# Two-layer latent transformer block with context cross-attention and MLPs

A Trainium2 kernel in Tile, and a series of changes to it. Each change is traced through the code, then its result is given.

The first layer runs two cross-attentions over 16 units (two attentions, four head groups, two batch halves): `prod` builds folded keys and values for one unit while `consume` runs `logits`, `turn` and `attend` for the unit before it, and an MLP and the projections for the second layer follow. `merge` interleaves these generators at trace time by fractional positions. Most matmuls split each operand into a float32r high and low part and add three products with `mm3`. The second layer loads stacked operands back from DRAM and pipelines `maxima(it + 1)`, `weighted(it)` and `finish(it - 1)`, and a last MLP writes the output. The framework derives all semaphores from tile accesses, and a slot passes to a later tile only after every access to the earlier one.

## The inputs

The reference program's inputs, by name, type and shape:

~~~text
x: float32 [8, 256, 256]
ctx_2048: float32 [8, 64, 256]
mask_BxS2_ik0: int32 [8, 64]
L0_xattn_ln1_scale: float32 [256]
L0_xattn_ln1_offset: float32 [256]
L0_xattn_wq1: float32 [256, 2048]
L0_xattn_bq1: float32 [2048]
L0_xattn_wk1: float32 [256, 2048]
L0_xattn_bk1: float32 [2048]
L0_xattn_wv1: float32 [256, 2048]
L0_xattn_bv1: float32 [2048]
L0_xattn_wo1: float32 [2048, 256]
L0_xattn_bo1: float32 [256]
L0_xattn_bias_k1: float32 [1, 1, 16, 128]
L0_xattn_bias_v1: float32 [1, 1, 16, 128]
L0_xattn_ln2_scale: float32 [256]
L0_xattn_ln2_offset: float32 [256]
L0_xattn_wq2: float32 [256, 2048]
L0_xattn_bq2: float32 [2048]
L0_xattn_wk2: float32 [256, 2048]
L0_xattn_bk2: float32 [2048]
L0_xattn_wv2: float32 [256, 2048]
L0_xattn_bv2: float32 [2048]
L0_xattn_wo2: float32 [2048, 256]
L0_xattn_bo2: float32 [256]
L0_xattn_bias_k2: float32 [1, 1, 16, 128]
L0_xattn_bias_v2: float32 [1, 1, 16, 128]
L0_xattn_ln_mlp_scale: float32 [256]
L0_xattn_ln_mlp_offset: float32 [256]
L0_xattn_w_fc1: float32 [256, 1024]
L0_xattn_b_fc1: float32 [1024]
L0_xattn_w_fc2: float32 [1024, 256]
L0_xattn_b_fc2: float32 [256]
L1_xattn_q_w: float32 [256, 256]
L1_xattn_q_b: float32 [256]
L1_xattn_kv_w: float32 [256, 512]
L1_xattn_kv_b: float32 [512]
L1_xattn_out_w: float32 [256, 256]
L1_xattn_out_b: float32 [256]
L1_xattn_postnorm_w: float32 [256]
L1_xattn_mlp_w1: float32 [256, 1024]
L1_xattn_mlp_b1: float32 [1024]
L1_xattn_mlp_w2: float32 [1024, 256]
L1_xattn_mlp_b2: float32 [256]
~~~

## The kernel

This version passes the check below.

~~~python
from contextlib import ExitStack
import concourse.bass as bass
from concourse import mybir
from concourse.masks import make_identity
from concourse._compat import with_exitstack
F32 = mybir.dt.float32
FR = mybir.dt.float32r
I32 = mybir.dt.int32
AF = mybir.ActivationFunctionType
ALU = mybir.AluOpType
AX = mybir.AxisListType
PSUM = bass.MemoryType.PSUM
P = 128
B, S, D, T = 8, 256, 256, 64
H, DH, F = 16, 128, 1024
NT = B * S // P
HG = 4
NG = H // HG
KV = T + 1
GW = HG * KV
NH, DL = 16, 16
NP = NH // 2
NK = T + S
QS1 = DH ** -0.5
QS2 = 1.0 / DL
BIG = float(2.0 ** 100)
_VEC = {}
_n = 0
for _nm, _w in (
    ("ln1s", 2), ("ln1o", 2), ("ln2s", 2), ("ln2o", 2), ("lnms", 2), ("lnmo", 2),
    ("bk1", 16), ("bv1", 16), ("bkey1", 16), ("bk2", 16), ("bv2", 16), ("bkey2", 16),
    ("bfc1", 8), ("qb", 2), ("kb", 2), ("pw", 2), ("mb1", 8),
):
    _VEC[_nm] = (_n, _w)
    _n += _w
NV = _n
_ROW = {n: i for i, n in enumerate(("bo1", "bo2", "bfc2", "vb", "ob", "mb2"))}
NR = len(_ROW)
def merge(*threads):
    order = sorted((a + (b - a) * (k + 0.5) / n, i) for i, (_, n, a, b) in enumerate(threads) for k in range(n))
    for _, i in order:
        next(threads[i][0], None)
    for g, *_ in threads:
        for _ in g:
            pass
@with_exitstack
def block_kernel(ctx: ExitStack, tc, A, out):
    nc = tc.nc
    V, SC, G, PE = nc.vector, nc.scalar, nc.gpsimd, nc.tensor
    cp = ctx.enter_context(tc.tile_pool(name="cp", bufs=1))
    sp = ctx.enter_context(tc.tile_pool(name="sp", bufs=4))
    dp = ctx.enter_context(tc.tile_pool(name="dp", bufs=1, space=bass.MemoryType.DRAM))
    ident = cp.tile([P, P], F32, name="ident")
    vec = cp.tile([P, NV], F32, name="vec")
    rows = cp.tile([P, NR, D], F32, name="rows")
    expo = cp.tile([P, 1], F32, name="expo")
    xs = [cp.tile([P, 2, D], F32, name=f"x{b}") for b in range(B)]
    def vc(name, i):
        o, w = _VEC[name]
        return vec[:, o + i:o + i + 1]
    def vs(name):
        o, w = _VEC[name]
        return vec[:, o:o + w]
    def rw(name, n=None):
        r = rows[:, _ROW[name], :]
        return r if n is None else r.unsqueeze(1).to_broadcast([P, n, D])
    def mv(eng, dst, src):
        eng.dma_start(out=dst.bitcast(F32) if dst.dtype == FR else dst,
                      in_=src.bitcast(F32) if src.dtype == FR else src)
    def split(hi, lo, src, eng_hi=None, eng_lo=None):
        (eng_hi or V).tensor_copy(hi, src)
        (eng_lo or V).tensor_tensor(lo, src, hi, ALU.subtract)
    def mm3(ps, lh, ll, rh, rl, first, last, **kw):
        PE.matmul(ps, lh, rh, start=first, stop=False, **kw)
        PE.matmul(ps, lh, rl, start=False, stop=False, **kw)
        PE.matmul(ps, ll, rh, start=False, stop=last, **kw)
    def rsqrt(r, n):
        r2 = sp.tile([P, n], F32, name=f"rsq{n}")
        G.tensor_tensor(r2, r, expo.to_broadcast([P, n]) if n > 1 else expo, ALU.pow)
        return r2
    def mlp_weights(i, wp, rp, tag, bufs):
        NF = F // P
        w1 = wp.tile([P, 2, 2, F], FR, name=f"w1_{i}", bufs=1)
        w2 = wp.tile([P, 2, NF, D], FR, name=f"w2_{i}", bufs=1)
        def gen():
            for k in range(2):
                r = rp.tile([P, F], F32, name="w1r", tag=tag, bufs=bufs)
                nc.sync.dma_start(out=r, in_=A[f"fc1_{i}"][k * P:(k + 1) * P, :])
                split(w1[:, 0, k], w1[:, 1, k], r, eng_lo=G)
                yield
            for k in range(2):
                r = rp.tile([P, NF // 2, D], F32, name="w2r", tag=tag, bufs=bufs)
                nc.sync.dma_start(out=r, in_=A[f"fc2_{i}"][k * F // 2:(k + 1) * F // 2, :].rearrange("(f p) d -> p f d", p=P))
                fs = slice(k * NF // 2, (k + 1) * NF // 2)
                split(w2[:, 0, fs], w2[:, 1, fs], r)
                yield
        return gen(), w1, w2
    def mlp(hT, w1, w2, func, bvec, gp, t1, t2, finish):
        NF = F // P
        h2 = [t2(), t2()]
        gts = {}
        def second(f):
            g = gts.pop(f)
            for q in range(2):
                qs = slice(q * P, (q + 1) * P)
                mm3(h2[q][:, :D], g[:, 0, qs], g[:, 1, qs], w2[:, 0, f], w2[:, 1, f], f == 0, f == NF - 1)
        for f in range(NF):
            ps = t1()
            fs = slice(f * P, (f + 1) * P)
            for k in range(2):
                mm3(ps[:, :S], w1[:, 0, k, fs], w1[:, 1, k, fs], hT[:, 0, k], hT[:, 1, k], k == 0, k == 1)
            ge = gp.tile([P, S], F32, name="ge", bufs=2)
            SC.activation(ge, ps[:, :S], func, bias=vc(bvec, f))
            gts[f] = gp.tile([P, 2, S], FR, name="gT", bufs=4)
            split(gts[f][:, 0], gts[f][:, 1], ge, eng_lo=G)
            if f >= 2:
                second(f - 2)
            yield
        second(NF - 2)
        second(NF - 1)
        finish(h2)
    qkd = [dp.tile([2, 2, P, 2 * S], FR, name=f"qkd{b}") for b in range(B)]
    vld = [dp.tile([P, 2 * NH * 32], F32, name=f"vld{b}") for b in range(B)]
    kcd = dp.tile([2, 51, NP, B * T], FR, name="kcd")
    cqd = dp.tile([3, NP * S], FR, name="cqd")
    ckd = dp.tile([2, NP * S], FR, name="ckd")
    vcd = dp.tile([B * T, NH * 32], F32, name="vcd")
    with ExitStack() as es:
        pool = lambda name, bufs=1, **kw: es.enter_context(tc.tile_pool(name=name, bufs=bufs, **kw))
        xa = pool("xa")
        hp = pool("hp", 8)
        lp = pool("lp", 2)
        ca = pool("ca", 2)
        ps_ = pool("ps", 2, space=PSUM)
        pes = ExitStack()
        pr = pes.enter_context(tc.tile_pool(name="pr", bufs=2))
        pj = lambda: ps_.tile([P, 512], F32, name="pjt", tag="pj", bufs=3)
        ctxT = xa.tile([P, 2, 2, B * T], FR, name="ctxT")
        sel = xa.tile([16, B], FR, name="sel")
        bkh = {i: xa.tile([P, 2, H], FR, name=f"bkh{i}") for i in (1, 2)}
        cb = {i: xa.tile([HG, 2, NG], F32, name=f"cb{i}") for i in (1, 2)}
        kb = {i: xa.tile([HG, 2, NG], FR, name=f"kb{i}") for i in (1, 2)}
        W = {}
        def gload(i, g):
            fs = slice(g * HG * DH, (g + 1) * HG * DH)
            wkr = pr.tile([P, 2, HG * DH], F32, name="wkr", tag="raw")
            nc.sync.dma_start(out=wkr, in_=A[f"wk{i}"][:, fs].rearrange("(k p) f -> p k f", p=P))
            wqr = pr.tile([P, HG, D], F32, name="wqr", tag="raw")
            nc.scalar.dma_start(out=wqr, in_=A[f"wqT{i}"][fs, :].rearrange("(h p) d -> p h d", p=P))
            bqb = pr.tile([P, HG * DH], F32, name="bqb", bufs=1)
            nc.sync.dma_start(out=bqb, in_=A[f"bq{i}"][:, fs].to_broadcast([P, HG * DH]))
            W[i, g] = {"wkr": wkr, "wqr": wqr, "bqb": bqb}
        def gsplit(i, g):
            w = W[i, g]
            wk = pr.tile([P, 2, 2 * HG * DH], FR, name="wk", bufs=1)
            split(wk[:, 0], wk[:, 1], w["wkr"].rearrange("p a b -> p (a b)"), eng_lo=G)
            w["wk"] = wk.rearrange("p l (k f) -> p l k f", k=2)
            yield
            wq = pr.tile([P, 2, HG * D], FR, name="wq", bufs=1)
            split(wq[:, 0], wq[:, 1], w["wqr"].rearrange("p a b -> p (a b)"), eng_lo=G)
            w["wq"] = wq.rearrange("p l (h d) -> p l h d", h=HG)
            yield
            z = pr.tile([P, 2, HG], F32, name="z")
            for k in range(2):
                zt = pr.tile([P, HG, DH], F32, name="zt", tag="t2", bufs=1)
                G.tensor_tensor(zt.rearrange("p h f -> p (h f)"), w["wkr"][:, k], w["bqb"], ALU.mult)
                V.tensor_reduce(z[:, k], zt, AX.X, ALU.add)
            zs = pr.tile([P, 2, 2, HG], FR, name="zs")
            split(zs[:, 0], zs[:, 1], z)
            fs = slice(g * HG * DH, (g + 1) * HG * DH)
            w["wvr"] = pr.tile([P, 2, HG * DH], F32, name="wvr", tag="raw")
            nc.scalar.dma_start(out=w["wvr"], in_=A[f"wv{i}"][:, fs].rearrange("(k p) f -> p k f", p=P))
            yield
            rp = pj()
            for k in range(2):
                mm3(rp[:HG], zs[:, 0, k], zs[:, 1, k], ctxT[:, 0, k], ctxT[:, 1, k], k == 0, k == 1)
            rf = pr.tile([HG, B * T], F32, name="rf", tag="t2", bufs=1)
            V.tensor_scalar(rf, rp[:HG], QS1, cb[i][:, 0, g:g + 1], ALU.mult, ALU.add)
            rs = pr.tile([HG, 2, B, KV], FR, name="rs", bufs=1)
            split(rs[:, 0, :, 0:T], rs[:, 1, :, 0:T], rf.rearrange("h (b t) -> h b t", t=T))
            for a in range(2):
                V.tensor_copy(rs[:, a, :, T], kb[i][:, a, g:g + 1].to_broadcast([HG, B]))
            w["br"] = ca.tile([2 * B, HG, KV], FR, name="br")
            for h in range(HG):
                mv(nc.sync, w["br"][:, h, :], rs[h:h + 1].rearrange("o a b t -> o (a b) t"))
            yield
        def gvalues(i, g):
            w = W[i, g]
            fs = slice(g * HG * DH, (g + 1) * HG * DH)
            w["wo"] = pr.tile([P, HG, D], F32, name="wo", tag="wo")
            nc.sync.dma_start(out=w["wo"], in_=A[f"wo{i}"][fs, :].rearrange("(h p) d -> p h d", p=P))
            wv = pr.tile([P, 2, 2 * HG * DH], FR, name="wv", bufs=1)
            split(wv[:, 0], wv[:, 1], w["wvr"].rearrange("p a b -> p (a b)"), eng_lo=G)
            w["wv"] = wv.rearrange("p l (k f) -> p l k f", k=2)
            yield
        units = [(i, g, bh) for i in (1, 2) for g in range(NG) for bh in range(2)]
        UD = {}
        LD = {}
        def prod(U):
            i, g, bh = units[U]
            w = W[i, g]
            ts = slice(bh * 4 * T, (bh + 1) * 4 * T)
            u = UD[U] = {"gt": ca.tile([P, 2, 2, 4, HG, KV], FR, name="gt", tag="gt"), "vw": {}}
            gt = u["gt"]
            for j in range(HG):
                h = g * HG + j
                f = slice(j * DH, (j + 1) * DH)
                kps = pj()
                for k in range(2):
                    mm3(kps[:, :4 * T], w["wk"][:, 0, k, f], w["wk"][:, 1, k, f],
                        ctxT[:, 0, k, ts], ctxT[:, 1, k, ts], k == 0, k == 1)
                kh = pr.tile([P, 2, 4, KV], FR, name="kh")
                kv = kps[:, :4 * T].rearrange("p (b t) -> p b t", t=T)
                SC.activation(kh[:, 0, :, 0:T], kv, AF.Identity, bias=vc(f"bk{i}", h))
                V.scalar_tensor_tensor(kh[:, 1, :, 0:T], kv, vc(f"bk{i}", h), kh[:, 0, :, 0:T],
                                       ALU.add, ALU.subtract)
                for a in range(2):
                    G.tensor_copy(kh[:, a, :, T:KV].rearrange("p b o -> p (b o)"),
                                  bkh[i][:, a, h:h + 1].to_broadcast([P, 4]))
                yield
                khf = kh.rearrange("p l b t -> p l (b t)")
                for m in range(2):
                    gps = pj()
                    ms = slice(m * P, (m + 1) * P)
                    mm3(gps[:, :GW], w["wq"][:, 0, j, ms], w["wq"][:, 1, j, ms], khf[:, 0], khf[:, 1], True, True)
                    gv = gps[:, :GW].rearrange("p (b t) -> p b t", t=KV)
                    SC.activation(gt[:, 0, m, :, j, :], gv, AF.Copy, scale=QS1)
                    V.scalar_tensor_tensor(gt[:, 1, m, :, j, :], gv, QS1, gt[:, 0, m, :, j, :],
                                           ALU.mult, ALU.subtract)
                yield
            for pr_ in range(HG // 2):
                vhs = []
                for j in (2 * pr_, 2 * pr_ + 1):
                    f = slice(j * DH, (j + 1) * DH)
                    vps = pj()
                    for k in range(2):
                        mm3(vps[:, :4 * T], w["wv"][:, 0, k, f], w["wv"][:, 1, k, f],
                            ctxT[:, 0, k, ts], ctxT[:, 1, k, ts], k == 0, k == 1)
                    vh = pr.tile([P, 4 * T], F32, name="vh", bufs=3)
                    SC.activation(vh, vps[:, :4 * T], AF.Identity, bias=vc(f"bv{i}", g * HG + j))
                    vhs.append(vh)
                    yield
                for b2 in range(2):
                    wps = pj()
                    for c in range(2):
                        for jj in range(2):
                            PE.matmul(wps[jj * T:(jj + 1) * T, c * D:(c + 1) * D],
                                      vhs[jj][:, (2 * b2 + c) * T:(2 * b2 + c + 1) * T],
                                      w["wo"][:, 2 * pr_ + jj, :], start=True, stop=True)
                    vw = u["vw"][pr_, b2] = ca.tile([P, 2, 2, D], FR, name="vw", tag="vw", bufs=6)
                    dst = vw.rearrange("p l b d -> p l (b d)")
                    SC.copy(dst[:, 0], wps)
                    V.tensor_tensor(dst[:, 1], wps, dst[:, 0], ALU.subtract)
                    yield
            if bh == 0:
                L = LD[i]
                if g == 0:
                    L["bvm"] = pr.tile([P, H, H], F32, name="bvm", bufs=1)
                    nc.sync.dma_start(out=L["bvm"], in_=A[f"bvm{i}"])
                    L["vwb"] = pr.tile([H, D], F32, name="vwb", bufs=1)
                vb = pj()
                for j in range(HG):
                    PE.matmul(vb[:H, :D], L["bvm"][:, g * HG + j, :], w["wo"][:, j, :], start=(j == 0), stop=(j == HG - 1))
                if g == 0:
                    V.tensor_copy(L["vwb"], vb[:H, :D])
                else:
                    V.tensor_tensor(L["vwb"], L["vwb"], vb[:H, :D], ALU.add)
                if g == NG - 1:
                    L["vwbs"] = ca.tile([H, 2, D], FR, name="vwbs", bufs=1)
                    split(L["vwbs"][:, 0], L["vwbs"][:, 1], L["vwb"])
        def logits(s):
            i, g, bh = units[s["U"]]
            b, bb, q = s["b"], s["b"] % 4, s["q"]
            hT, gt = hTs[i, b], UD[s["U"]]["gt"]
            qs = slice(q * P, (q + 1) * P)
            lg = ps_.tile([P, 512], F32, name="lg", tag="lg", bufs=2)
            for m in range(2):
                mm3(lg[:, :GW], hT[:, 0, m, qs], hT[:, 1, m, qs],
                    gt[:, 0, m, bb].rearrange("p h t -> p (h t)"),
                    gt[:, 1, m, bb].rearrange("p h t -> p (h t)"), m == 0, False)
            PE.matmul(lg[:, :GW], sel[:, b:b + 1].to_broadcast([16, P]), W[i, g]["br"].rearrange("p h t -> p (h t)"), start=False, stop=True)
            lv = lg[:, :GW].rearrange("p (h t) -> p h t", t=KV)
            nm = sp.tile([P, HG], F32, name="nm")
            V.tensor_reduce(nm, lv, AX.X, ALU.max, negate=True)
            e = s["e"] = ca.tile([P, HG, KV], F32, name="e", bufs=3)
            sm = sp.tile([P, HG], F32, name="sm")
            for j in range(HG):
                SC.activation(e[:, j], lv[:, j], AF.Exp, bias=nm[:, j:j + 1], accum_out=sm[:, j:j + 1])
            rc = sp.tile([P, HG], F32, name="rc")
            V.reciprocal(rc, sm)
            pt = s["p"] = ca.tile([P, HG, T], F32, name="p")
            G.tensor_tensor(pt, e[:, :, 0:T], rc.unsqueeze(2).to_broadcast([P, HG, T]), ALU.mult)
            G.tensor_tensor(LD[i]["pb"][:, b, q, g * HG:(g + 1) * HG], e[:, :, T], rc, ALU.mult)
        def turn(s):
            i, g, bh = units[s["U"]]
            tp = ps_.tile([P, 512], F32, name="tp", bufs=1)
            for pr_ in range(2):
                PE.transpose(tp[:, pr_ * P:(pr_ + 1) * P],
                             s["p"][:, 2 * pr_:2 * pr_ + 2].rearrange("p h t -> p (h t)"), ident)
            pT = s["pT"] = ca.tile([P, 2, 2 * P], FR, name="pT")
            SC.copy(pT[:, 0], tp[:, :2 * P])
            V.tensor_tensor(pT[:, 1], tp[:, :2 * P], pT[:, 0], ALU.subtract)
            if g == NG - 1:
                PE.transpose(tp[:H, 2 * P:3 * P], LD[i]["pb"][:, s["b"], s["q"], :], ident)
                pbT = s["pbT"] = ca.tile([H, 2, P], FR, name="pbT", bufs=2)
                SC.copy(pbT[:, 0], tp[:H, 2 * P:3 * P])
                V.tensor_tensor(pbT[:, 1], tp[:H, 2 * P:3 * P], pbT[:, 0], ALU.subtract)
        def attend(s):
            i, g, bh = units[s["U"]]
            b, bb, q = s["b"], s["b"] % 4, s["q"]
            last = g == NG - 1
            vw, pT = UD[s["U"]]["vw"], s["pT"]
            av = ps_.tile([P, 512], F32, name="av", tag="av", bufs=2)
            for pr_ in range(2):
                c = slice(pr_ * P, (pr_ + 1) * P)
                v = vw[pr_, bb // 2]
                mm3(av[:, :D], pT[:, 0, c], pT[:, 1, c], v[:, 0, bb % 2], v[:, 1, bb % 2],
                    pr_ == 0, pr_ == 1 and not last)
            if last:
                vb, pbT = LD[i]["vwbs"], s["pbT"]
                mm3(av[:, :D], pbT[:, 0], pbT[:, 1], vb[:, 0], vb[:, 1], False, True)
            V.tensor_tensor(xs[b][:, q], xs[b][:, q], av[:, :D], ALU.add)
        pend = []
        def consume(U):
            i, g, bh = units[U]
            if g == 0 and bh == 0:
                LD[i]["pb"] = ca.tile([P, B, 2, H], F32, name="pb")
            for bb in range(4):
                for q in range(2):
                    s = {"U": U, "b": 4 * bh + bb, "q": q}
                    logits(s)
                    pend.append(s)
                    yield
                    if len(pend) > 1:
                        turn(pend[-2])
                    yield
                    if len(pend) > 2:
                        attend(pend.pop(0))
                    yield
        hTs = {}
        def transposed(src, scale=None, offset=None):
            ps = pj().rearrange("p (k s) -> p k s", k=2)
            for q in range(2):
                for k in range(2):
                    PE.transpose(ps[:, k, q * P:(q + 1) * P], src[:, q, k * P:(k + 1) * P], ident)
            hT = hp.tile([P, 2, 2, S], FR, name="hT")
            if scale is None:
                SC.copy(hT[:, 0], ps)
                V.tensor_tensor(hT[:, 1], ps, hT[:, 0], ALU.subtract)
            else:
                full = lp.tile([P, 2, S], F32, name="tfull")
                for k in range(2):
                    SC.activation(full[:, k], ps[:, k], AF.Identity, scale=vc(scale, k), bias=vc(offset, k))
                    SC.activation(hT[:, 0, k], ps[:, k], AF.Identity, scale=vc(scale, k), bias=vc(offset, k))
                V.tensor_tensor(hT[:, 1], full, hT[:, 0], ALU.subtract)
            return hT
        def layernorm(n, b, scale, offset, row):
            x = xs[b]
            st = sp.tile([P, 2, 6], F32, name="st")
            mom = sp.tile([P, 2, 2], F32, name="mom")
            for q in range(2):
                V.bn_stats(st[:, q], x[:, q])
                V.bn_aggr(mom[:, q], st[:, q])
            r = sp.tile([P, 2], F32, name="var")
            V.tensor_scalar(r, mom[:, :, 1], 1e-5, None, ALU.add)
            r = rsqrt(r, 2)
            y = lp.tile([P, 2, D], F32, name="xn")
            for q in range(2):
                V.tensor_scalar(y[:, q], x[:, q], mom[:, q, 0:1], r[:, q:q + 1], ALU.subtract, ALU.mult)
            G.tensor_tensor(x, x, rw(row, 2), ALU.add)
            yield
            hTs[n, b] = transposed(y, scale, offset)
            yield
        def norms(n, bs):
            scale, offset, row = {1: ("ln1s", "ln1o", "bo1"), 2: ("ln2s", "ln2o", "bo2"), 3: ("lnms", "lnmo", "bfc2")}[n]
            for b in bs:
                yield from layernorm(n, b, scale, offset, row)
        craw = pr.tile([P, 2, B * T], F32, name="craw", tag="wo")
        nc.scalar.dma_start(out=craw, in_=A["ctxT"].rearrange("(k p) n -> p k n", p=P))
        gload(1, 0)
        nc.scalar.dma_start(out=vec, in_=A["vecs"])
        for b in range(B):
            (nc.sync if b % 2 else nc.scalar).dma_start(out=xs[b], in_=A["x"][b * S:(b + 1) * S, :].rearrange("(q p) d -> p q d", p=P))
        nc.scalar.dma_start(out=rows, in_=A["rows"].unsqueeze(0).to_broadcast([P, NR, D]))
        make_identity(nc, ident)
        V.memset(expo, -0.5)
        split(ctxT[:, 0], ctxT[:, 1], craw)
        t0 = ca.tile([P, 2 * 4 * 2 * GW], F32, name="t0", tag="gt")
        self_ = t0[:16, 0:B]
        V.memset(self_, 0.0)
        for base in (0, -B):
            G.affine_select(out=self_, in_=self_, pattern=[[-1, B]], compare_op=ALU.not_equal,
                            fill=1.0, base=base, channel_multiplier=1)
        V.tensor_copy(sel, self_)
        for i in (1, 2):
            LD[i] = {}
            split(bkh[i][:, 0], bkh[i][:, 1], vs(f"bkey{i}"))
            o = B * P
            hv = t0[:HG, o:o + 3 * NG * DH].rearrange("j (a g f) -> j a g f", a=3, g=NG)
            nc.sync.dma_start(out=hv, in_=A[f"hv{i}"].rearrange("a (g j) f -> j a g f", j=HG))
            o += 3 * NG * DH
            tmp = t0[:HG, o:o + NG * DH].rearrange("j (g f) -> j g f", g=NG)
            for a in range(2):
                V.tensor_tensor(tmp, hv[:, 0], hv[:, 1 + a], ALU.mult)
                V.tensor_reduce(cb[i][:, a], tmp, AX.X, ALU.add)
            V.tensor_scalar(cb[i], cb[i], QS1, None, ALU.mult)
            split(kb[i][:, 0], kb[i][:, 1], cb[i][:, 1])
        merge((gsplit(1, 0), 4, 0.0, 0.3), (norms(1, range(4)), 8, 0.3, 1.0))
        merge((gvalues(1, 0), 1, 0.0, 0.1), (prod(0), 16, 0.0, 1.0))
        nu = len(units)
        for U, (i, g, bh) in enumerate(units):
            th = [(consume(U), 24, 0.0, 1.0)]
            nxt = None if U + 2 >= nu else units[U + 2][:2]
            if bh == 0:
                if nxt:
                    gload(*nxt)
                    th.append((gsplit(*nxt), 4, 0.5, 1.0))
            elif U + 1 < nu:
                th.append((gvalues(*units[U + 1][:2]), 1, 0.0, 0.1))
            if U + 1 < nu:
                th.append((prod(U + 1), 16, 0.0, 1.0))
            if U in (0, 8):
                th.append((norms(i, range(4, 8)), 8, 0.0, 0.9))
            if (g, bh) == (NG - 1, 1):
                th.append((norms(i + 1, range(4)), 8, 0.3, 1.0))
            if U == nu - 1:
                pes.close()
                m0 = es.enter_context(tc.tile_pool(name="m0", bufs=2))
                wg, w1, w2 = mlp_weights(0, m0, m0, "raw", 2)
                th.append((wg, 4, 0.0, 0.3))
            merge(*th)
        while pend:
            if len(pend) == 1 or "pT" not in pend[-1]:
                turn(pend[-1])
            attend(pend.pop(0))
        LW = ca.tile([P, 3, 2, 2, D], FR, name="LW", tag="gt")
        for n, nm in enumerate(("qw", "kw", "vw")):
            r = m0.tile([P, 2, D], F32, name="wraw", tag="raw")
            nc.sync.dma_start(out=r, in_=A[nm].rearrange("(k p) d -> p k d", p=P))
            if nm == "qw":
                V.tensor_scalar(r, r, QS2, None, ALU.mult)
            split(LW[:, n, 0], LW[:, n, 1], r, eng_lo=G)
        qbs = xa.tile([P, 2], F32, name="qbs")
        V.tensor_scalar(qbs, vs("qb"), QS2, None, ALU.mult)
        def context():
            con = m0.tile([1, B * T], I32, name="mi", tag="raw")
            nc.sync.dma_start(out=con, in_=A["mask"].rearrange("b t -> (b t)").unsqueeze(0))
            mr = m0.tile([1, B * T], FR, name="mr", bufs=1)
            cst = ca.tile([1, 2, NP * S], FR, name="cst", tag="gt")
            V.memset(cst[:, 0].bitcast(F32), 1.0)
            V.memset(cst[:, 1].bitcast(F32), 0.0)
            mv(nc.sync, cqd[0:1], cst[:, 0])
            mv(nc.sync, cqd[1:3].unsqueeze(0), cst[:, 1:2].to_broadcast([1, 2, NP * S]))
            neg = ca.tile([1, 1024], FR, name="neg", tag="vw", bufs=6)
            V.memset(neg.bitcast(F32), -1.0)
            mv(nc.sync, ckd.rearrange("r (k f) -> (r k) f", f=1024).unsqueeze(0), neg.unsqueeze(1).to_broadcast([1, 4, 1024]))
            mf = m0.tile([1, B * T], F32, name="mf", tag="raw")
            V.tensor_copy(mf, con)
            V.tensor_scalar(mr, mf, 0.0, -BIG, ALU.is_equal, ALU.mult)
            for j in range(2):
                mv(nc.sync, kcd[j, 48:49], mr.unsqueeze(1).to_broadcast([1, NP, B * T]))
                mv(nc.sync, kcd[j, 49:51].rearrange("r (k p) f -> (r k) (p f)", p=2).unsqueeze(0),
                   neg.unsqueeze(1).to_broadcast([1, 8, 1024]))
            for m in range(2):
                kcf = ca.tile([P, 2, B * T], FR, name="kcf", tag="vw", bufs=6)
                ps = pj()
                ms = slice(m * P, (m + 1) * P)
                for k in range(2):
                    mm3(ps, LW[:, 1, 0, k, ms], LW[:, 1, 1, k, ms], ctxT[:, 0, k], ctxT[:, 1, k], k == 0, k == 1)
                SC.activation(kcf[:, 0], ps, AF.Identity, bias=vc("kb", m))
                V.scalar_tensor_tensor(kcf[:, 1], ps, vc("kb", m), kcf[:, 0], ALU.add, ALU.subtract)
                for j in range(2):
                    for a, c in ((0, 0), (0, 1), (1, 2)):
                        mv(nc.sync, kcd[j, 16 * c:16 * c + 16, m::2].rearrange("d pm f -> (d pm) f"),
                           kcf[64 * j:64 * j + 64, a])
                yield
            for c in range(4):
                v32 = ca.tile([P, 2, NH, 32], F32, name="v32", tag="vw", bufs=6)
                vpart(v32[:, 0], ctxT, slice(c * P, (c + 1) * P))
                nc.sync.dma_start(out=vcd[c * P:(c + 1) * P], in_=v32[:, 0].rearrange("p h d -> p (h d)"))
                yield
        def vpart(dst, xT, cs):
            ps = pj()
            for k in range(2):
                mm3(ps[:, :D], xT[:, 0, k, cs], xT[:, 1, k, cs], LW[:, 2, 0, k], LW[:, 2, 1, k], k == 0, k == 1)
            G.memset(dst[:, :, DL:], 1.0)
            V.tensor_tensor(dst[:, :, 0:DL], ps[:, :D].rearrange("p (h d) -> p h d", d=DL),
                            rw("vb").rearrange("p (h d) -> p h d", d=DL), ALU.add)
        def project(b):
            xT = transposed(xs[b])
            for x, bias in enumerate((qbs, vs("kb"))):
                s = ca.tile([P, 2, 2, S], FR, name="sqk", tag="vw", bufs=6)
                for m in range(2):
                    ms = slice(m * P, (m + 1) * P)
                    ps = pj()
                    for k in range(2):
                        mm3(ps[:, :S], LW[:, x, 0, k, ms], LW[:, x, 1, k, ms], xT[:, 0, k], xT[:, 1, k], k == 0, k == 1)
                    SC.activation(s[:, 0, m], ps[:, :S], AF.Identity, bias=bias[:, m:m + 1])
                    V.scalar_tensor_tensor(s[:, 1, m], ps[:, :S], bias[:, m:m + 1], s[:, 0, m], ALU.add, ALU.subtract)
                    yield
                mv(nc.sync, qkd[b][:, x].rearrange("a p f -> p a f"), s.rearrange("p a m f -> p a (m f)"))
            v32 = ca.tile([P, 2, NH, 32], F32, name="v32", tag="vw", bufs=6)
            for c in range(2):
                vpart(v32[:, c], xT, slice(c * P, (c + 1) * P))
                yield
            nc.sync.dma_start(out=vld[b], in_=v32.rearrange("p c h d -> p (c h d)"))
        def fin0(b):
            def f(h2):
                for q in range(2):
                    V.tensor_tensor(xs[b][:, q], xs[b][:, q], h2[q][:, :D], ALU.add)
            return f
        t2 = [lambda: ps_.tile([P, 512], F32, name="h2", tag="av", bufs=2),
              lambda: ps_.tile([P, 512], F32, name="h2", tag="lg", bufs=2)]
        for b in range(B + 1):
            th = []
            if b < B:
                th.append((mlp(hTs[3, b], w1, w2, AF.Gelu, "bfc1", m0, pj, t2[b % 2], fin0(b)), 9, 0.0, 1.0))
            if b == 0:
                th.append((norms(3, range(4, 8)), 8, 0.0, 1.0))
            if b == 1:
                th.append((context(), 6, 0.0, 1.0))
            if b > 0:
                th.append((project(b - 1), 6, 0.1, 1.0))
            merge(*th)
    c0 = ctx.enter_context(tc.tile_pool(name="c0", bufs=1))
    les = ExitStack()
    c1 = les.enter_context(tc.tile_pool(name="c1", bufs=1))
    wk = les.enter_context(tc.tile_pool(name="wk", bufs=2))
    ps_ = les.enter_context(tc.tile_pool(name="pl", bufs=2, space=PSUM))
    lps = lambda: ps_.tile([P, 512], F32, name="l1ps", tag="l1ps", bufs=2)
    NB, NQ = 2, 3
    qst = [c1.tile([P, NP, S], FR, name=f"qst{n}") for n in range(NQ)]
    kst = [c1.tile([P, NP, 2 * NK], FR, name=f"kst{n}") for n in range(NQ)]
    lat = (slice(0, S), slice(NK + T, 2 * NK))
    cxt = (slice(S, NK), slice(NK, NK + T))
    vst = [c1.tile([P, 3, NH, 32], F32, name=f"vst{n}") for n in range(NB)]
    def slot(n):
        V.memset(qst[n].bitcast(F32), 0.0)
        G.memset(kst[n][:, :NP // 2].bitcast(F32), 0.0)
        (G if n else V).memset(kst[n][:, NP // 2:].bitcast(F32), 0.0)
        for j in range(2):
            r = 64 * j + 49
            mv(nc.scalar, kst[n][r:r + 2, :, lat[j]], ckd.rearrange("r (p f) -> r p f", p=NP))
    def stacks(b):
        qt, kt, vt = qst[b % NQ], kst[b % NQ], vst[b % NB]
        for j in range(2):
            sq = qkd[b][:, 0, 64 * j:64 * j + 64].rearrange("a (d pm) f -> a d (pm f)", pm=4)
            mv(nc.sync, qt[64 * j:64 * j + 32].rearrange("d p f -> d (p f)"), sq)
            mv(nc.sync, qt[64 * j + 32:64 * j + 48].rearrange("d p f -> d (p f)"), sq[0])
            sk = qkd[b][:, 1, 64 * j:64 * j + 64].rearrange("a (d pm) (m q) -> a d (pm m) q", pm=4, m=2)
            mv(nc.sync, qt[64 * j + 48:64 * j + 51].rearrange("d p f -> d (p f)"), cqd)
            mv(nc.sync, kt[64 * j:64 * j + 16, :, lat[j]], sk[0])
            mv(nc.sync, kt[64 * j + 16:64 * j + 48, :, lat[j]], sk)
            mv(nc.sync, kt[64 * j:64 * j + 51, :, cxt[j]], kcd[j, :, :, b * T:(b + 1) * T])
    def vload(b):
        vt = vst[b % NB]
        nc.sync.dma_start(out=vt[:, 0:2].rearrange("p c h d -> p (c h d)"), in_=vld[b])
        nc.sync.dma_start(out=vt[:, 2].rearrange("p h d -> p (h d)"),
                          in_=vcd[b * T:(b + 1) * T].unsqueeze(0).to_broadcast([2, T, NH * 32]))
    def maxima(b):
        qt, kt = qst[b % NQ], kst[b % NQ]
        h4 = NP // 2
        for hf in range(2):
            mxs = [sp.tile([P, 2, h4], F32, name="mx") for _ in range(2)]
            for q in range(2):
                for pi in range(h4):
                    p = h4 * hf + pi
                    for j in range(2):
                        mp = ps_.tile([P, 512], F32, name="mxp", bufs=3)
                        PE.matmul(mp[:, :NK], qt[:, p, q * P:(q + 1) * P], kt[:, p, NK * j:NK * j + NK], start=True, stop=True)
                        V.tensor_reduce(mxs[q][:, j, pi:pi + 1], mp[:, :NK], AX.X, ALU.max)
                    if (q, pi) != (1, h4 - 1):
                        yield
            mT = wk.tile([NP, 2, S], FR, name="mT", bufs=1)
            mp = lps()
            for q in range(2):
                PE.transpose(mp[:NP, q * P:(q + 1) * P], mxs[q].rearrange("p j n -> p (j n)"), ident)
            SC.copy(mT[:, 0], mp[:NP, :S])
            V.tensor_tensor(mT[:, 1], mp[:NP, :S], mT[:, 0], ALU.subtract)
            for j in range(2):
                for a in range(2):
                    r = 64 * j + 49 + a
                    mv(nc.sync, qt[r:r + 1, h4 * hf:h4 * hf + h4], mT[h4 * j:h4 * j + h4, a, :])
            yield
    os_ = {}
    def weighted(b):
        qt, kt, vt = qst[b % NQ], kst[b % NQ], vst[b % NB]
        o = os_[b] = wk.tile([P, 4, S], F32, name="o", bufs=1)
        pend, avs = [], {}
        def flush():
            gg, pts = pend.pop(0)
            g, g2 = divmod(gg, 2)
            if g2 == 0:
                avs[g] = ps_.tile([P, 2, S], F32, name="avp", bufs=1)
            for c in range(3):
                for hh in range(4):
                    h = 4 * gg + hh
                    e2, e1 = pts[hh // 2]
                    j = h % 2
                    dst = avs[g][32 * hh:32 * hh + 32, g2, :]
                    if c < 2:
                        PE.matmul(dst, vt[:, c, h, :], e2[:, j, c, :], start=(c == 0), stop=False,
                                  skip_group_check=True)
                    else:
                        r = slice(64 * j, 64 * j + 64)
                        PE.matmul(dst, vt[r, 2, h, :], e1[r, :], start=False, stop=True, skip_group_check=True)
            if g2:
                SC.copy(o[:, 2 * g:2 * g + 2], avs[g])
        for gg in range(4):
            pts = {}
            for pi in range(2):
                if pi and pend:
                    flush()
                    yield
                p = 2 * gg + pi
                e2 = wk.tile([P, 2, 2, S], F32, name="e2", bufs=3)
                for j in range(2):
                    sc2 = ps_.tile([P, 2, S], F32, name="sc2")
                    for c in range(2):
                        PE.matmul(sc2[:, c], kt[:, p, lat[j].start + c * P:lat[j].start + (c + 1) * P], qt[:, p, :], start=True, stop=True)
                    SC.activation(e2[:, j], sc2, AF.Exp)
                    if j == 0:
                        yield
                sc1 = lps()
                PE.matmul(sc1[:, :S], kt[:, p, S:S + P], qt[:, p, :], start=True, stop=True)
                e1 = wk.tile([P, S], F32, name="e1", bufs=4)
                SC.activation(e1, sc1[:, :S], AF.Exp)
                pts[pi] = (e2, e1)
                yield
            pend.append((gg, pts))
        flush()
    ys = {}
    def finish(b):
        o = os_.pop(b)
        xo = wk.tile([P, 2, D], F32, name="xo", bufs=1)
        G.tensor_tensor(xo, xs[b], rw("ob", 2), ALU.add)
        oT = lps().rearrange("p (k s) -> p k s", k=2)
        for q in range(2):
            qs = slice(q * P, (q + 1) * P)
            tp = lps().rearrange("p (h d) -> p h d", d=32)
            for g in range(4):
                PE.transpose(tp[:, 4 * g:4 * g + 4].rearrange("p h d -> p (h d)"), o[:, g, qs], ident)
            rc = sp.tile([P, NH], F32, name="rc1")
            V.reciprocal(rc, tp[:, :, DL])
            at = wk.tile([P, NH, DL], F32, name="at", bufs=1)
            V.tensor_tensor(at, tp[:, :, 0:DL], rc.unsqueeze(2).to_broadcast([P, NH, DL]), ALU.mult)
            yield
            for k in range(2):
                PE.transpose(oT[:, k, qs], at[:, 8 * k:8 * k + 8].rearrange("p h d -> p (h d)"), ident)
        on = wk.tile([P, 2, 2, S], FR, name="on", bufs=1)
        SC.copy(on[:, 0], oT)
        V.tensor_tensor(on[:, 1], oT, on[:, 0], ALU.subtract)
        yield
        z = wk.tile([P, 2, D], F32, name="z", bufs=1)
        for q in range(2):
            ps = lps()
            for k in range(2):
                qs = slice(q * P, (q + 1) * P)
                mm3(ps[:, :D], on[:, 0, k, qs], on[:, 1, k, qs], ow[:, 0, k], ow[:, 1, k], k == 0, k == 1)
            y = wk.tile([P, D], F32, name="y")
            V.tensor_tensor(y, ps[:, :D], xo[:, q], ALU.add)
            ss = sp.tile([P, 1], F32, name="ss")
            SC.activation(z[:, q], y, AF.Square, accum_out=ss)
            V.tensor_scalar(ss, ss, 1.0 / D, 1e-6, ALU.mult, ALU.add)
            V.tensor_scalar(z[:, q], y, rsqrt(ss, 1), None, ALU.mult)
            yield
        G.tensor_tensor(xs[b], xs[b], rw("mb2", 2), ALU.add)
        ps = lps().rearrange("p (k s) -> p k s", k=2)
        for q in range(2):
            for k in range(2):
                PE.transpose(ps[:, k, q * P:(q + 1) * P], z[:, q, k * P:(k + 1) * P], ident)
        yT = ys[b] = c0.tile([P, 2, S], F32, name=f"yT{b}")
        for k in range(2):
            SC.activation(yT[:, k], ps[:, k], AF.Copy, scale=vc("pw", k))
    ow = c1.tile([P, 2, 2, D], FR, name="ow")
    for it in range(-2, B + 1):
        th = []
        if it + 2 < B:
            if it + 2 < NQ:
                slot(it + 2)
            stacks(it + 2)
        if 0 <= it < B:
            th.append((weighted(it), 19, 0.0, 1.0))
        if 0 <= it + 1 < B:
            vload(it + 1)
            th.append((maxima(it + 1), 16, 0.0, 0.9))
        if it == -1:
            r = wk.tile([P, 2, D], F32, name="wraw", tag="e2", bufs=3)
            nc.scalar.dma_start(out=r, in_=A["ow"].rearrange("(k p) d -> p k d", p=P))
            split(ow[:, 0], ow[:, 1], r, eng_lo=G)
            wg, w1, w2 = mlp_weights(1, c0, wk, "e2", 3)
            th.append((wg, 4, 0.0, 1.0))
        if 0 <= it - 1:
            th.append((finish(it - 1), 5, 0.0, 0.5))
        merge(*th)
    les.close()
    def fin1(b):
        def f(h2):
            ot = m1.tile([P, 2, D], F32, name="ot")
            for q in range(2):
                V.tensor_tensor(ot[:, q], h2[q][:, :D], xs[b][:, q], ALU.add)
            nc.sync.dma_start(out=out[b * S:(b + 1) * S, :].rearrange("(q p) d -> p q d", p=P), in_=ot)
        return f
    m1 = ctx.enter_context(tc.tile_pool(name="m1", bufs=2))
    p1 = ctx.enter_context(tc.tile_pool(name="p1", bufs=3, space=PSUM))
    for b in range(B):
        yT = m1.tile([P, 2, 2, S], FR, name="yTs")
        split(yT[:, 0], yT[:, 1], ys[b])
        for _ in mlp(yT, w1, w2, AF.Gelu_apprx_tanh, "mb1", m1, lambda: p1.tile([P, 512], F32, name="h1"),
                     lambda: p1.tile([P, 512], F32, name="h2", bufs=4), fin1(b)):
            pass
def kernel(**inp):
    import numpy as np
    import concourse.bacc as bacc
    import concourse.tile as tile
    from concourse.bass_utils import run_bass_kernel_spmd
    v = {k: np.asarray(a) for k, a in inp.items()}
    L0 = lambda n: v["L0_xattn_" + n]
    L1 = lambda n: v["L1_xattn_" + n]
    qk = lambda a: np.moveaxis(a.reshape(-1, 4, 2, 2, DL), 1, -1).reshape(a.shape)
    col = lambda a: a.reshape(-1, P).T
    vecs = {
        "ln1s": L0("ln1_scale"), "ln1o": L0("ln1_offset"), "ln2s": L0("ln2_scale"), "ln2o": L0("ln2_offset"),
        "lnms": L0("ln_mlp_scale"), "lnmo": L0("ln_mlp_offset"), "bfc1": L0("b_fc1"),
        "qb": qk(L1("q_b")), "kb": qk(L1("kv_b")[0::2]), "pw": L1("postnorm_w"), "mb1": L1("mlp_b1"),
    }
    for i in (1, 2):
        vecs[f"bk{i}"], vecs[f"bv{i}"], vecs[f"bkey{i}"] = L0(f"bk{i}"), L0(f"bv{i}"), L0(f"bias_k{i}").reshape(-1)
    rows = {"bo1": L0("bo1"), "bo2": L0("bo2"), "bfc2": L0("b_fc2"), "vb": L1("kv_b")[1::2],
            "ob": L1("out_b"), "mb2": L1("mlp_b2")}
    arr = {
        "x": v["x"].reshape(B * S, D),
        "ctxT": v["ctx_2048"].reshape(B * T, D).T,
        "mask": v["mask_BxS2_ik0"],
        "vecs": np.concatenate([col(vecs[n]) for n in _VEC], axis=1),
        "rows": np.stack([rows[n] for n in _ROW]),
        "fc1_0": L0("w_fc1"), "fc2_0": L0("w_fc2"), "fc1_1": L1("mlp_w1"), "fc2_1": L1("mlp_w2"),
        "qw": qk(L1("q_w")), "kw": qk(L1("kv_w")[:, 0::2]), "vw": L1("kv_w")[:, 1::2], "ow": L1("out_w"),
    }
    for i in (1, 2):
        arr[f"wk{i}"], arr[f"wv{i}"], arr[f"wo{i}"] = L0(f"wk{i}"), L0(f"wv{i}"), L0(f"wo{i}")
        arr[f"wqT{i}"] = L0(f"wq{i}").T
        arr[f"bq{i}"] = L0(f"bq{i}").reshape(1, -1)
        arr[f"hv{i}"] = np.stack([L0(f"bq{i}").reshape(H, DH), L0(f"bk{i}").reshape(H, DH),
                                  L0(f"bias_k{i}").reshape(H, DH)])
        m = np.zeros((P, H, H), np.float32)
        bv = L0(f"bias_v{i}").reshape(H, DH)
        for h in range(H):
            m[:, h, h] = bv[h]
        arr[f"bvm{i}"] = m
    nc = bacc.Bacc("TRN2", target_bir_lowering=False, num_devices=1)
    arr = {k: np.ascontiguousarray(a) for k, a in arr.items()}
    aps = {k: nc.dram_tensor(f"in_{k}", a.shape, mybir.dt.from_np(a.dtype), kind="ExternalInput").ap()
           for k, a in arr.items()}
    o = nc.dram_tensor("out_0", (B * S, D), F32, kind="ExternalOutput").ap()
    with tile.TileContext(nc, schedule_with_timeline_sim=True) as tc:
        block_kernel(tc, aps, o)
    r = run_bass_kernel_spmd(nc, [{f"in_{k}": a for k, a in arr.items()}], core_ids=[0])
    return r.results[0]["out_0"].reshape(B, S, D)
~~~

## The check

Each version is built for the chip and then run in the instruction-level simulator with its race detector on. The run must end, and the outputs must be finite and agree with the reference within bounds. A version can fail by a data race (a PSUM bank conflict among them), a semaphore race, a deadlock, NaN or inf, wrong values, a read of memory that it has not written, or a refusal by the build. The simulator fills memory that was never written with NaN and refuses most reads of bytes that still belong to an earlier tile. Tile gives a tile its slot at its first write; tiles of one tag take their slots in the order in which the code first writes them, while other ready work may be reordered; a deadlock over slots is found when the kernel is built.

## Change 1, to the kernel above

~~~diff
--- before.py
+++ after.py
@@ -136,7 +136,7 @@
         pr = pes.enter_context(tc.tile_pool(name="pr", bufs=2))
         pj = lambda: ps_.tile([P, 512], F32, name="pjt", tag="pj", bufs=3)
         ctxT = xa.tile([P, 2, 2, B * T], FR, name="ctxT")
-        sel = xa.tile([16, B], FR, name="sel")
+        sel = xa.tile([16, B, P], FR, name="sel")
         bkh = {i: xa.tile([P, 2, H], FR, name=f"bkh{i}") for i in (1, 2)}
         cb = {i: xa.tile([HG, 2, NG], F32, name=f"cb{i}") for i in (1, 2)}
         kb = {i: xa.tile([HG, 2, NG], FR, name=f"kb{i}") for i in (1, 2)}
@@ -278,7 +278,7 @@
                 mm3(lg[:, :GW], hT[:, 0, m, qs], hT[:, 1, m, qs],
                     gt[:, 0, m, bb].rearrange("p h t -> p (h t)"),
                     gt[:, 1, m, bb].rearrange("p h t -> p (h t)"), m == 0, False)
-            PE.matmul(lg[:, :GW], sel[:, b:b + 1].to_broadcast([16, P]), W[i, g]["br"].rearrange("p h t -> p (h t)"), start=False, stop=True)
+            PE.matmul(lg[:, :GW], sel[:, b, :], W[i, g]["br"].rearrange("p h t -> p (h t)"), start=False, stop=True)
             lv = lg[:, :GW].rearrange("p (h t) -> p h t", t=KV)
             nm = sp.tile([P, HG], F32, name="nm")
             V.tensor_reduce(nm, lv, AX.X, ALU.max, negate=True)
@@ -302,7 +302,7 @@
             V.tensor_tensor(pT[:, 1], tp[:, :2 * P], pT[:, 0], ALU.subtract)
             if g == NG - 1:
                 PE.transpose(tp[:H, 2 * P:3 * P], LD[i]["pb"][:, s["b"], s["q"], :], ident)
-                pbT = s["pbT"] = ca.tile([H, 2, P], FR, name="pbT", bufs=2)
+                pbT = s["pbT"] = ca.tile([H, 2, P], FR, name="pbT", bufs=1)
                 SC.copy(pbT[:, 0], tp[:H, 2 * P:3 * P])
                 V.tensor_tensor(pbT[:, 1], tp[:H, 2 * P:3 * P], pbT[:, 0], ALU.subtract)
         def attend(s):
@@ -386,10 +386,10 @@
         V.memset(expo, -0.5)
         split(ctxT[:, 0], ctxT[:, 1], craw)
         t0 = ca.tile([P, 2 * 4 * 2 * GW], F32, name="t0", tag="gt")
-        self_ = t0[:16, 0:B]
+        self_ = t0[:16, 0:B * P].rearrange("a (b p) -> a b p", p=P)
         V.memset(self_, 0.0)
         for base in (0, -B):
-            G.affine_select(out=self_, in_=self_, pattern=[[-1, B]], compare_op=ALU.not_equal,
+            G.affine_select(out=self_, in_=self_, pattern=[[-1, B], [0, P]], compare_op=ALU.not_equal,
                             fill=1.0, base=base, channel_multiplier=1)
         V.tensor_copy(sel, self_)
         for i in (1, 2):
@@ -527,7 +527,7 @@
     c1 = les.enter_context(tc.tile_pool(name="c1", bufs=1))
     wk = les.enter_context(tc.tile_pool(name="wk", bufs=2))
     ps_ = les.enter_context(tc.tile_pool(name="pl", bufs=2, space=PSUM))
-    lps = lambda: ps_.tile([P, 512], F32, name="l1ps", tag="l1ps", bufs=2)
+    lps = lambda: ps_.tile([P, 512], F32, name="l1ps", tag="l1ps", bufs=3)
     NB, NQ = 2, 3
     qst = [c1.tile([P, NP, S], FR, name=f"qst{n}") for n in range(NQ)]
     kst = [c1.tile([P, NP, 2 * NK], FR, name=f"kst{n}") for n in range(NQ)]
@@ -566,7 +566,7 @@
                 for pi in range(h4):
                     p = h4 * hf + pi
                     for j in range(2):
-                        mp = ps_.tile([P, 512], F32, name="mxp", bufs=3)
+                        mp = ps_.tile([P, 512], F32, name="mxp")
                         PE.matmul(mp[:, :NK], qt[:, p, q * P:(q + 1) * P], kt[:, p, NK * j:NK * j + NK], start=True, stop=True)
                         V.tensor_reduce(mxs[q][:, j, pi:pi + 1], mp[:, :NK], AX.X, ALU.max)
                     if (q, pi) != (1, h4 - 1):
~~~

The change stores `sel` expanded to `[16, B, P]`, gives `pbT` one slot, and moves one PSUM slot from `mxp` to `l1ps`. Two things are to be checked: whether `turn` can wait for the single `pbT` slot without blocking the earlier step's `attend` that frees it, and whether `affine_select` with the added `[0, P]` axis sets exactly rows `b` and `b + B` of each block.

`consume` traces `logits` of step n, `turn(pend[-2])` of step n − 1, then `attend(pend.pop(0))` of step n − 2. In the last group `turn` first writes `pbT` while step n − 2 still owns the one slot, and the `attend` that frees it is traced later. That `attend` reads `pT` (two slots) and `pbT` of its own step, both already copied from `tp`, plus `vw` and `vwbs`, and takes one of two `av` slots. It needs nothing from the waiting `turn`, and a waiting write does not hold back other ready work, so the slot comes free.

`affine_select` evaluates base + partition − b + 0·p and fills 1.0 where that is zero: partition b for base 0, partition b + 8 for base −8, over all 128 columns. Those are the high and low rows of `br`. `self_` ends at column 1,024, where `hv` starts.

`sel` grows to 4,096 bytes and `pbT` returns 1,024; the tiles of `pr` and of the SBUF pools open with it total 212,032 of about 212,800 bytes. PSUM needs 3 + 2 + 1 + 2 = 8 banks, so everything fits.

Verdict: it passes the check.

Result: the version passed the check.

## Change 2, on top of change 1

~~~diff
--- before.py
+++ after.py
@@ -302,7 +302,7 @@
             V.tensor_tensor(pT[:, 1], tp[:, :2 * P], pT[:, 0], ALU.subtract)
             if g == NG - 1:
                 PE.transpose(tp[:H, 2 * P:3 * P], LD[i]["pb"][:, s["b"], s["q"], :], ident)
-                pbT = s["pbT"] = ca.tile([H, 2, P], FR, name="pbT", bufs=1)
+                pbT = s["pbT"] = ca.tile([H, 2, P], FR, name="pbT", bufs=2)
                 SC.copy(pbT[:, 0], tp[:H, 2 * P:3 * P])
                 V.tensor_tensor(pbT[:, 1], tp[:H, 2 * P:3 * P], pbT[:, 0], ALU.subtract)
         def attend(s):
@@ -527,7 +527,7 @@
     c1 = les.enter_context(tc.tile_pool(name="c1", bufs=1))
     wk = les.enter_context(tc.tile_pool(name="wk", bufs=2))
     ps_ = les.enter_context(tc.tile_pool(name="pl", bufs=2, space=PSUM))
-    lps = lambda: ps_.tile([P, 512], F32, name="l1ps", tag="l1ps", bufs=3)
+    lps = lambda: ps_.tile([P, 512], F32, name="l1ps", tag="l1ps", bufs=2)
     NB, NQ = 2, 3
     qst = [c1.tile([P, NP, S], FR, name=f"qst{n}") for n in range(NQ)]
     kst = [c1.tile([P, NP, 2 * NK], FR, name=f"kst{n}") for n in range(NQ)]
~~~

The change gives `pbT` two slots again and returns the `l1ps` tag to two slots, keeping the expanded `sel` and the default slots of `mxp`. Two things are to be checked: whether the second `pbT` slot fits in SBUF beside the wider `sel` and the other open pools, and whether two `l1ps` slots let `finish` hold `oT` while `tp`, `sc1` and `mp` proceed.

`sel` takes 8 × 128 × 4 = 4,096 bytes per partition and each `pbT` slot 1,024. With tiles rounded to 32 bytes, the pools around `pr` take: `cp` 23,616, `sp` 1,664, `xa` 12,704, `hp` 32,768, `lp` 8,192, and `ca` 75,424 (`gt` 33,280, `vw` 24,576, `pT` 4,096, `e` 3,168, `br` 2,112, and 2,048 each for `p`, `pb`, `vwbs`, `pbT`). The sum is 154,368. The Trainium skill's page "SBUF — State Buffer" leaves 208 KiB usable, 212,992 bytes, so at most 58,624 remain.

`pr` holds `raw`, `wo`, `wk`, `wq`, `wv` at 8,192 each, `rs` and `kh` at 4,160 each, `vh` 3,072, `bqb` and `t2` 2,048 each, `bvm` and `vwb` 1,024 each, `z` and `zs` 192 together: 58,688. That exceeds what remains.

At `l1ps`, `oT` keeps one slot and the second `tp`, next in code, takes the other; PSUM needs 2 + 2 + 1 + 2 = 7 banks. That place holds, but SBUF cannot hold `pr`, and the build refuses the pool.

Verdict: the build refuses it.

Result: the version was refused by the build.

~~~text
ValueError: Not enough space for pool "pr" with 57.3125 kb per partition, max_allocated=0 in MemoryType.SB. There was 57.09375 kb per partition left
  Pool allocated at kernel.py:136
  line 757, in kernel: block_kernel(tc, aps, o)
~~~

## Change 3, on top of change 1

~~~diff
--- before.py
+++ after.py
@@ -180,7 +180,7 @@
             split(rs[:, 0, :, 0:T], rs[:, 1, :, 0:T], rf.rearrange("h (b t) -> h b t", t=T))
             for a in range(2):
                 V.tensor_copy(rs[:, a, :, T], kb[i][:, a, g:g + 1].to_broadcast([HG, B]))
-            w["br"] = ca.tile([2 * B, HG, KV], FR, name="br")
+            w["br"] = pr.tile([2 * B, HG, KV], FR, name="br")
             for h in range(HG):
                 mv(nc.sync, w["br"][:, h, :], rs[h:h + 1].rearrange("o a b t -> o (a b) t"))
             yield
~~~

The change allocates the `br` tile of `gsplit` from the `pr` pool instead of `ca`, with two slots in either pool. Two things are to be checked: whether the last unit's `logits`, traced after `pes.close()`, still read `br` before the `m0` tiles overwrite its bytes, and whether the two `br` slots rotate only after both units of the older group have read theirs.

`W[2, 3]["br"]` is read by units 14 and 15, and `pes.close()` precedes the `merge` that traces unit 15's eight `logits`. The framework schedules after the whole kernel is traced, and a tile's release depends on every accessor, those eight matmuls included. An `m0` tile takes its bytes at its first write, which waits for that release. The `logits` read `hT`, `gt`, `sel` and `br`, none from `m0`, so they proceed while `w1` and `w2` wait, and no circle forms.

Eight `br` tiles are written: `gsplit(1, 0)` before the loop, then one at each even U from 0 to 12. At U = 2n the tile of group n + 1 takes the slot of group n − 1. Its readers are the 16 `logits` of units 2n − 2 and 2n − 1, all traced before that `merge`, and none needs the newer `br`.

Two slots of 1,040 bytes, rounded to 1,056, move 2,112 bytes from `ca` to `pr`. Both pools are open together, so the SBUF total is unchanged and still fits.

Verdict: it passes the check.

Result: the version passed the check.

## Change 4, on top of change 3

~~~diff
--- before.py
+++ after.py
@@ -527,7 +527,7 @@
     c1 = les.enter_context(tc.tile_pool(name="c1", bufs=1))
     wk = les.enter_context(tc.tile_pool(name="wk", bufs=2))
     ps_ = les.enter_context(tc.tile_pool(name="pl", bufs=2, space=PSUM))
-    lps = lambda: ps_.tile([P, 512], F32, name="l1ps", tag="l1ps", bufs=3)
+    lps = lambda: ps_.tile([P, 512], F32, name="l1ps", tag="l1ps", bufs=2)
     NB, NQ = 2, 3
     qst = [c1.tile([P, NP, S], FR, name=f"qst{n}") for n in range(NQ)]
     kst = [c1.tile([P, NP, 2 * NK], FR, name=f"kst{n}") for n in range(NQ)]
~~~

The change lowers the slots of the `l1ps` tag in the `pl` pool from three to two, leaving `mxp`, `avp` and `sc2` as they are. Two things are to be checked: whether `finish` can hold `oT` while its second `tp` obtains the other slot, and whether an `sc1` waiting on `e1`, `avp` and `o` can always release its slot without needing a later `l1ps` tile.

`pl` now needs 2 + 2 + 1 + 2 = 7 of 8 banks. In `finish` the first `tp` is released by `rc` and `at`. `oT` is first written by the transposes of that `at`, and the second `tp` is the next `l1ps` tile, with no yield between. So `oT` holds one slot and the second `tp` takes the other. Its `at` reuses the single slot that the first half of `oT` has finished reading, then `oT` is completed and the `on` copies release it. No further `l1ps` tile is needed.

An `sc1` is released by the `SC.activation` into `e1`. `e1` has four slots, so this waits for the `flush` that read the tile four pairs back. That `flush` waits for the single `avp`, freed by `SC.copy(o[:, 2 * g:2 * g + 2], avs[g])`, and `o` waits for the previous `finish` to transpose its `o`. `merge` places that second `tp` at 0.15 and the first copy into `o` at 0.605. Every link leads to an `l1ps` tile earlier in code, and each `l1ps` tile but `oT`, the `mp` of `maxima` included, is written and read within one step of its generator, so the rotation always advances.

Verdict: it passes the check.

Result: the version passed the check.
